# A change to a kernel

A Trainium2 kernel in Tile for eight cores. Each change is traced through the code before it is run; then its result is given, and at the end why.

## The reference

~~~python
import numpy as np
import jax
import jax.numpy as jnp
def _softmax(x, axis=-1):
    return jax.nn.softmax(x, axis=axis)
def _gelu(x):
    return jax.nn.gelu(x, approximate=True)
def _silu(x):
    return jax.nn.silu(x)
def _sigmoid(x):
    return jax.nn.sigmoid(x)
def _layernorm(x, axis=-1, eps=1e-05):
    m = jnp.mean(x, axis=axis, keepdims=True)
    v = jnp.var(x, axis=axis, keepdims=True)
    return (x - m) / jnp.sqrt(v + eps)
def _scatter_add(tgt, idx, src, axis=0):
    return tgt.at[idx].add(src)
def _segment_sum(src, seg, n):
    return jax.ops.segment_sum(src, seg, n)
kernel_name = 'mk_sandwich_d1_jaxref_r2_cc0a2e'
def setup_float32(seed: int=0):
    np.random.seed(seed)
    _w = jnp.asarray
    def _L0_attn_setup():
        import jax, jax.numpy as jnp
        import numpy as np
        B, S, D = (8, 1024, 512)
        key = jax.random.key(0)
        x = jax.random.normal(key, (B, S, D), dtype=jnp.float32)
        return {'x': x}
    _L0_attn_in = _L0_attn_setup()
    def _L0_ffn_setup():
        import jax, jax.numpy as jnp
        import numpy as np
        NUM_EXPERTS = 8
        TOP_K = 2
        D_MODEL = 512
        EXPERT_CAP = 256
        B, S = (4, 1024)
        key = jax.random.key(0)
        ks = jax.random.split(key, 4)
        scale = 1.0 / np.sqrt(D_MODEL)
        x = jax.random.normal(ks[0], (B, S, D_MODEL), dtype=jnp.float32)
        gate_w = jax.random.normal(ks[1], (D_MODEL, NUM_EXPERTS), dtype=jnp.float32) * scale
        w1 = jax.random.normal(ks[2], (NUM_EXPERTS, D_MODEL, EXPERT_CAP), dtype=jnp.float32) * scale
        b1 = jnp.zeros((NUM_EXPERTS, EXPERT_CAP), dtype=jnp.float32)
        w2 = jax.random.normal(ks[3], (NUM_EXPERTS, EXPERT_CAP, D_MODEL), dtype=jnp.float32) * (1.0 / np.sqrt(EXPERT_CAP))
        b2 = jnp.zeros((NUM_EXPERTS, D_MODEL), dtype=jnp.float32)
        return {'x': x, 'gate_w': gate_w, 'w1': w1, 'b1': b1, 'w2': w2, 'b2': b2}
    _L0_ffn_in = _L0_ffn_setup()
    _d = {'L0_attn_x': _L0_attn_in['x'], 'L0_ffn_gate_w': _L0_ffn_in['gate_w'], 'L0_ffn_w1': _L0_ffn_in['w1'], 'L0_ffn_b1': _L0_ffn_in['b1'], 'L0_ffn_w2': _L0_ffn_in['w2'], 'L0_ffn_b2': _L0_ffn_in['b2']}
    _x0 = _d['L0_attn_x']
    _d['L0_attn_x'] = jax.random.normal(jax.random.fold_in(jax.random.key(0), 1), (8, 1024, 512), dtype=_x0.dtype)
    del _x0
    return _d
def reference_float32(L0_attn_x, L0_ffn_gate_w, L0_ffn_w1, L0_ffn_b1, L0_ffn_w2, L0_ffn_b2):
    def _L0_attn_ref(x):
        import jax, jax.numpy as jnp
        import numpy as np
        B, S, D = (8, 1024, 512)
        scores = jnp.einsum('bid,bjd->bij', x, x)
        attn = jax.nn.softmax(scores, axis=1)
        context = jnp.einsum('bij,bjd->bid', attn, x)
        return context
    def _L0_ffn_ref(x, gate_w, w1, b1, w2, b2):
        import jax, jax.numpy as jnp
        import numpy as np
        NUM_EXPERTS = 8
        TOP_K = 2
        D_MODEL = 512
        EXPERT_CAP = 256
        B, S = (4, 1024)
        Bx, Sx, D = x.shape
        xt = x.reshape(-1, D)
        gates = jax.nn.softmax(xt @ gate_w, axis=-1)
        topk_g, topk_i = jax.lax.top_k(gates, TOP_K)
        tok_w = topk_g.sum(axis=-1)
        sel = (topk_i[:, :, None] == jnp.arange(NUM_EXPERTS)[None, None, :]).any(axis=1)
        h = jax.nn.gelu(jnp.einsum('nd,edh->enh', xt, w1) + b1[:, None, :], approximate=False)
        y = jnp.einsum('enh,ehd->end', h, w2) + b2[:, None, :]
        out = jnp.einsum('end,ne,n->nd', y, sel.astype(x.dtype), tok_w)
        return out.reshape(Bx, Sx, D)
    x = L0_attn_x
    x = x + _layernorm(_L0_attn_ref(_layernorm(x, axis=-1)), axis=-1)
    x = x + _layernorm(_L0_ffn_ref(_layernorm(x, axis=-1), L0_ffn_gate_w, L0_ffn_w1, L0_ffn_b1, L0_ffn_w2, L0_ffn_b2), axis=-1)
    return x
_drawn_inputs = setup_float32
def setup_float32(seed=0):
    import zlib
    import numpy as np
    out = dict(_drawn_inputs(seed))
    spreads = {'L0_ffn_b1': (0.0, 0.1), 'L0_ffn_b2': (0.0, 0.1)}
    factors = {}
    for name, (base, spread) in spreads.items():
        noise = np.random.default_rng([zlib.crc32(name.encode()), seed]).standard_normal(out[name].shape)
        drawn = base * np.exp(spread * noise) if base else spread * noise
        out[name] = jnp.asarray(drawn.astype(out[name].dtype))
    for name, factor in factors.items():
        out[name] = (out[name] * factor).astype(out[name].dtype)
    return out
def setup_inputs():
    return {k: jnp.asarray(v).astype(jnp.bfloat16) for k, v in setup_float32(0).items()}
def reference(**inputs):
    out = reference_float32(**{k: v.astype(jnp.float32) for k, v in inputs.items()})
    return jax.tree.map(lambda v: v.astype(jnp.bfloat16), out)
~~~

## The kernel

This version passes the check below.

~~~python
import math
import concourse.bass as bass
from concourse import mybir
from concourse.libnrt import (
    PhysicalAddress,
    get_dma_mask_from_physical,
    logical_to_physical_core_id,
)
from concourse.masks import make_identity
ACT = mybir.ActivationFunctionType
ALU = mybir.AluOpType
AX = mybir.AxisListType
BF = mybir.dt.bfloat16
F32 = mybir.dt.float32
EPS = 1e-5
def input_shard_spec():
    return {"L0_attn_x": (("core_a", "core_b", "hbm"), None, None)}
def kernel(tc, ins, outs):
    nc = tc.nc
    x, gw = ins["L0_attn_x"], ins["L0_ffn_gate_w"]
    w1, b1, w2, b2 = ins["L0_ffn_w1"], ins["L0_ffn_b1"], ins["L0_ffn_w2"], ins["L0_ffn_b2"]
    out = outs[0]
    V, A, G, T = nc.vector, nc.scalar, nc.gpsimd, nc.tensor
    NT = 8
    with (
        tc.tile_pool(name="const", bufs=1) as cp,
        tc.tile_pool(name="big", bufs=1) as bp,
        tc.tile_pool(name="work", bufs=3) as wp,
        tc.tile_pool(name="small", bufs=8) as sp,
        tc.psum_pool(name="ps2", bufs=2) as ps2,
        tc.psum_pool(name="ps1", bufs=2) as ps1,
    ):
        recv = bp.tile([128, 7, NT, 512], BF, name="recv")
        xs = bp.tile([128, NT, 512], BF, name="xs")
        for t in range(NT):
            nc.sync.dma_start(out=xs[:, t, :], in_=x[0, t * 128:(t + 1) * 128, :])
        w1s = bp.tile([128, 8, 4, 256], BF, name="w1s")
        w2s = bp.tile([128, 8, 2, 512], BF, name="w2s")
        gws = cp.tile([128, 4, 8], BF, name="gws")
        b1s = cp.tile([128, 8, 2], BF, name="b1s")
        b1f = cp.tile([128, 8, 2], F32, name="b1f")
        b2s = cp.tile([8, 512], BF, name="b2s")
        with nc.allow_non_contiguous_dma("small weights"):
            A.dma_start(out=gws[:], in_=gw.rearrange("(k p) e -> p k e", p=128))
            A.dma_start(out=b1s[:], in_=b1.rearrange("e (c p) -> p e c", p=128))
        A.dma_start(out=b2s[:], in_=b2[:, :])
        for e in range(8):
            A.dma_start(out=w1s[:, e], in_=w1[e].rearrange("(k p) h -> p k h", p=128))
            A.dma_start(out=w2s[:, e], in_=w2[e].rearrange("(c p) d -> p c d", p=128))
        V.tensor_copy(b1f[:], b1s[:])
        ident = cp.tile([128, 128], BF, name="ident")
        make_identity(nc, ident[:])
        neg_half = cp.tile([128, 8], F32, name="neg_half")
        G.memset(neg_half[:], -0.5)
        esel = cp.tile([8, 8, 128], BF, name="esel")
        V.tensor_copy(esel[:], ident[0:8, 0:8].unsqueeze(2).to_broadcast([8, 8, 128]))
        def stats(src):
            st = sp.tile([128, 6], F32, name="st")
            mv = sp.tile([128, 2], F32, name="mv")
            V.bn_stats(st[:], src)
            V.bn_aggr(mv[:], st[:])
            return mv
        def rstd_of(var):
            ve = sp.tile([128, 1], F32, name="ve")
            r = sp.tile([128, 1], F32, name="r")
            V.tensor_scalar(ve[:], var, EPS, None, ALU.add)
            G.tensor_tensor(r[:], ve[:], neg_half[:, 0:1], ALU.pow)
            return r
        xnT = bp.tile([128, 4, 1024], BF, name="xnT")
        P = bp.tile([128, NT, 1024], BF, name="P")
        vhi = bp.tile([128, NT, 512], BF, name="vhi")
        vlo = bp.tile([128, NT, 512], BF, name="vlo")
        x1 = bp.tile([128, NT, 512], F32, name="x1")
        xtT, ob = xnT, vhi
        mvs, rs = [], []
        for t in range(NT):
            mv = cp.tile([128, 2], F32, name=f"mv0_{t}")
            st = sp.tile([128, 6], F32, name="st")
            V.bn_stats(st[:], xs[:, t, :])
            V.bn_aggr(mv[:], st[:])
            ve = sp.tile([128, 1], F32, name="ve")
            r = cp.tile([128, 1], F32, name=f"r0_{t}")
            V.tensor_scalar(ve[:], mv[:, 1:2], EPS, None, ALU.add)
            G.tensor_tensor(r[:], ve[:], neg_half[:, 0:1], ALU.pow)
            mvs.append(mv)
            rs.append(r)
            xn = wp.tile([128, 512], BF, name="xn")
            V.tensor_scalar(xn[:], xs[:, t, :], mv[:, 0:1], r[:], ALU.subtract, ALU.mult)
            tp = ps1.tile([128, 4, 128], BF, name="tp")
            for k in range(4):
                T.transpose(tp[:, k, :], xn[:, k * 128:(k + 1) * 128], ident[:])
            A.copy(xnT[:, :, t * 128:(t + 1) * 128], tp[:])
        for j in range(NT):
            s = ps2.tile([128, 1024], F32, name="s")
            for h in range(2):
                for k in range(4):
                    T.matmul(s[:, h * 512:(h + 1) * 512], lhsT=xnT[:, k, j * 128:(j + 1) * 128],
                             rhs=xnT[:, k, h * 512:(h + 1) * 512], start=(k == 0), stop=(k == 3))
            nm = sp.tile([128, 1], F32, name="nm")
            V.reduce_max(nm[:], s[:], axis=AX.X, negate=True)
            sm = sp.tile([128, 1], F32, name="sm")
            A.activation(P[:, j, :], s[:], ACT.Exp, bias=nm[:], accum_out=sm[:])
            a = sp.tile([128, 1], F32, name="a")
            V.reciprocal(a[:], sm[:])
            V.tensor_mul(a[:], a[:], rs[j][:])
            v32 = wp.tile([128, 512], F32, name="v32")
            V.tensor_scalar(v32[:], xs[:, j, :], mvs[j][:, 0:1], a[:], ALU.subtract, ALU.mult)
            V.tensor_copy(vhi[:, j, :], v32[:])
            G.tensor_tensor(vlo[:, j, :], v32[:], vhi[:, j, :], ALU.subtract)
        crs = []
        sels, tws = [], []
        selT = cp.tile([8, 1024], BF, name="selT")
        for i in range(NT):
            c = ps1.tile([128, 512], F32, name="c")
            sl = slice(i * 128, (i + 1) * 128)
            for j in range(NT):
                T.matmul(c[:], lhsT=P[:, j, sl], rhs=vhi[:, j, :], start=(j == 0), stop=False)
            T.matmul(c[:], lhsT=P[:, i, sl], rhs=vlo[:, i, :], start=False, stop=True)
            mv = stats(c[:])
            r = rstd_of(mv[:, 1:2])
            V.scalar_tensor_tensor(x1[:, i, :], c[:], r[:], xs[:, i, :], ALU.mult, ALU.add)
            cr = cp.tile([128, 1], F32, name=f"cr{i}")
            V.tensor_mul(cr[:], mv[:, 0:1], r[:])
            crs.append(cr)
            mv2 = stats(x1[:, i, :])
            r2 = rstd_of(mv2[:, 1:2])
            xt32 = wp.tile([128, 512], F32, name="xt32")
            xth = wp.tile([128, 512], BF, name="xth")
            xtl = wp.tile([128, 512], BF, name="xtl")
            V.tensor_scalar(xt32[:], x1[:, i, :], mv2[:, 0:1], r2[:], ALU.subtract, ALU.mult)
            A.copy(xth[:], xt32[:])
            G.tensor_tensor(xtl[:], xt32[:], xth[:], ALU.subtract)
            tp = ps1.tile([128, 4, 128], BF, name="tp")
            for k in range(4):
                T.transpose(tp[:, k, :], xth[:, k * 128:(k + 1) * 128], ident[:])
            A.copy(xtT[:, :, sl], tp[:])
            tpl = ps1.tile([128, 4, 128], BF, name="tp")
            for k in range(4):
                T.transpose(tpl[:, k, :], xtl[:, k * 128:(k + 1) * 128], ident[:])
            xtlT = wp.tile([128, 4, 128], BF, name="xtlT")
            A.copy(xtlT[:], tpl[:])
            lg = ps1.tile([128, 8], F32, name="c")
            for k in range(4):
                T.matmul(lg[:], lhsT=xtT[:, k, sl], rhs=gws[:, k, :], start=(k == 0), stop=False)
            for k in range(4):
                T.matmul(lg[:], lhsT=xtlT[:, k, :], rhs=gws[:, k, :], start=False, stop=(k == 3))
            lgs = sp.tile([128, 8], F32, name="lgs")
            V.tensor_copy(lgs[:], lg[:])
            mx = sp.tile([128, 8], F32, name="mx")
            V.max(mx[:], lgs[:])
            nm = sp.tile([128, 1], F32, name="nm2")
            V.tensor_scalar(nm[:], mx[:, 0:1], -1.0, None, ALU.mult)
            es = sp.tile([128, 8], F32, name="es")
            se = sp.tile([128, 1], F32, name="se")
            A.activation(es[:], mx[:], ACT.Exp, bias=nm[:], accum_out=se[:])
            V.reciprocal(se[:], se[:])
            tw = cp.tile([128, 1], F32, name=f"tw{i}")
            V.tensor_add(tw[:], es[:, 0:1], es[:, 1:2])
            V.tensor_mul(tw[:], tw[:], se[:])
            tws.append(tw)
            sel = sp.tile([128, 8], BF, name="sel")
            V.tensor_scalar(sel[:], lgs[:], mx[:, 1:2], None, ALU.is_ge)
            tps = ps1.tile([8, 128], BF, name="tp")
            T.transpose(tps[:], sel[:], ident[:])
            V.tensor_copy(selT[:, sl], tps[:])
        hT = P[:].rearrange("p e (c n) -> p e c n", c=2)
        for g in range(2):
            gs = slice(g * 512, (g + 1) * 512)
            for e in range(8):
                sb_ps = ps1.tile([128, 512], F32, name="c")
                T.matmul(sb_ps[:], lhsT=esel[:, e, :], rhs=selT[:, gs], start=True, stop=True)
                sb = wp.tile([128, 512], BF, name="sb")
                V.tensor_copy(sb[:], sb_ps[:])
                hp = ps2.tile([128, 2, 512], F32, name="s")
                for c2 in range(2):
                    for k in range(4):
                        T.matmul(hp[:, c2, :], lhsT=w1s[:, e, k, c2 * 128:(c2 + 1) * 128],
                                 rhs=xtT[:, k, gs], start=(k == 0), stop=(k == 3))
                for c2 in range(2):
                    hg = wp.tile([128, 512], BF, name="hg")
                    A.activation(hg[:], hp[:, c2, :], ACT.Gelu, bias=b1f[:, e, c2:c2 + 1])
                    V.tensor_mul(hT[:, e, c2, :], hg[:], sb[:])
            for tt in range(4):
                i = g * 4 + tt
                f = ps1.tile([128, 512], F32, name="c")
                T.matmul(f[:], lhsT=selT[:, i * 128:(i + 1) * 128], rhs=b2s[:], start=True, stop=False)
                for e in range(8):
                    for c2 in range(2):
                        T.matmul(f[:], lhsT=hT[:, e, c2, tt * 128:(tt + 1) * 128], rhs=w2s[:, e, c2, :],
                                 start=False, stop=(e == 7 and c2 == 1))
                mv = stats(f[:])
                w2q = sp.tile([128, 1], F32, name="w2q")
                V.tensor_mul(w2q[:], tws[i][:], tws[i][:])
                V.tensor_mul(w2q[:], w2q[:], mv[:, 1:2])
                r = rstd_of(w2q[:])
                V.tensor_mul(r[:], r[:], tws[i][:])
                cc = sp.tile([128, 1], F32, name="cc")
                V.scalar_tensor_tensor(cc[:], mv[:, 0:1], r[:], crs[i][:], ALU.mult, ALU.add)
                x1c = wp.tile([128, 512], F32, name="x1c")
                V.tensor_scalar(x1c[:], x1[:, i, :], cc[:], None, ALU.subtract)
                V.scalar_tensor_tensor(ob[:, i, :], f[:], r[:], x1c[:], ALU.mult, ALU.add)
        with tc.collective(replica_groups=[list(range(8))], shared_outs=[recv[:]], sems=NT) as cc:
            for arm in tc.SwitchCoreId([mybir.EngineType.Pool, mybir.EngineType.SP], n=128):
                rank = arm.logical % 8
                root = logical_to_physical_core_id(arm.logical - rank, arm.node_id_4, trn_type="TRN2")
                if rank == 0:
                    cc.wait_entry_barrier(synchronizes=[recv[:]])
                    inc = 0
                    for r in range(1, 8):
                        ph = logical_to_physical_core_id(arm.logical + r, arm.node_id_4, trn_type="TRN2")
                        inc += bin(get_dma_mask_from_physical(ph, root)).count("1")
                    for t in range(NT):
                        nc.sync.dma_start(out=out[0, t * 128:(t + 1) * 128, :], in_=ob[:, t, :])
                        cc.wait_inc(cc.sems[t], inc, acquire=[recv[:, :, t, :]])
                        nc.sync.dma_start(
                            out=out[1:8, t * 128:(t + 1) * 128, :].rearrange("r p d -> p r d"),
                            in_=recv[:, :, t, :])
                else:
                    pa = PhysicalAddress.from_phys(root, node_id=arm.node_id_4)
                    for t in range(NT):
                        cc.remote_dma(recv[:, rank - 1, t, :], ob[:, t, :], remote_sem=cc.sems[t],
                                      pid=pa.pnc, routing_id=pa.rid,
                                      dma_engine_mask=get_dma_mask_from_physical(arm.pa.phys, root))
~~~

## The check

Each version is built for the chip and then run in the instruction-level simulator with its race detector on. The run must end, and the outputs must be finite and agree with the reference within bounds. A version can fail by a data race, a semaphore race, a deadlock, NaN or inf, wrong values, a read of memory that it has not written, or a refusal by the build. The simulator fills memory that was never written with NaN and refuses most reads of bytes that still belong to an earlier tile. Tile gives a tile its slot at its first write; tiles of one tag take their slots in the order in which the code first writes them, while other ready work may be reordered; a deadlock over slots is found when the kernel is built.

## Change 1, to the kernel above

~~~diff
--- before.py
+++ after.py
@@ -1,4 +1,3 @@
-import math
 import concourse.bass as bass
 from concourse import mybir
 from concourse.libnrt import (
@@ -10,9 +9,15 @@
 ACT = mybir.ActivationFunctionType
 ALU = mybir.AluOpType
 AX = mybir.AxisListType
+ET = mybir.EngineType
 BF = mybir.dt.bfloat16
 F32 = mybir.dt.float32
+I32 = mybir.dt.int32
+U32 = mybir.dt.uint32
 EPS = 1e-5
+NE = 8
+D = 512
+NT = 8
 def input_shard_spec():
     return {"L0_attn_x": (("core_a", "core_b", "hbm"), None, None)}
 def kernel(tc, ins, outs):
@@ -20,76 +25,103 @@
     x, gw = ins["L0_attn_x"], ins["L0_ffn_gate_w"]
     w1, b1, w2, b2 = ins["L0_ffn_w1"], ins["L0_ffn_b1"], ins["L0_ffn_w2"], ins["L0_ffn_b2"]
     out = outs[0]
-    V, A, G, T = nc.vector, nc.scalar, nc.gpsimd, nc.tensor
-    NT = 8
+    V, A, G, T, S = nc.vector, nc.scalar, nc.gpsimd, nc.tensor, nc.sync
+    groups = [(0, 4), (4, 8)]
     with (
         tc.tile_pool(name="const", bufs=1) as cp,
         tc.tile_pool(name="big", bufs=1) as bp,
         tc.tile_pool(name="work", bufs=3) as wp,
-        tc.tile_pool(name="small", bufs=8) as sp,
+        tc.tile_pool(name="small", bufs=4) as sp,
+        tc.tile_pool(name="dram", bufs=1, space=bass.MemoryType.DRAM) as dp,
         tc.psum_pool(name="ps2", bufs=2) as ps2,
         tc.psum_pool(name="ps1", bufs=2) as ps1,
     ):
-        recv = bp.tile([128, 7, NT, 512], BF, name="recv")
-        xs = bp.tile([128, NT, 512], BF, name="xs")
+        recv = bp.tile([128, 7, NT, D], BF, name="recv")
+        xs = bp.tile([128, NT, D], BF, name="xs")
+        gws = cp.tile([128, 4, NE], BF, name="gws")
+        b1s = cp.tile([128, NE, 2], BF, name="b1s")
+        w1s = bp.tile([128, NE * 1024], BF, name="w1s")
+        w2s = bp.tile([128, NE * 1024], BF, name="w2s")
+        b2B = bp.tile([128, NE * D], BF, name="b2B")
         for t in range(NT):
-            nc.sync.dma_start(out=xs[:, t, :], in_=x[0, t * 128:(t + 1) * 128, :])
-        w1s = bp.tile([128, 8, 4, 256], BF, name="w1s")
-        w2s = bp.tile([128, 8, 2, 512], BF, name="w2s")
-        gws = cp.tile([128, 4, 8], BF, name="gws")
-        b1s = cp.tile([128, 8, 2], BF, name="b1s")
-        b1f = cp.tile([128, 8, 2], F32, name="b1f")
-        b2s = cp.tile([8, 512], BF, name="b2s")
+            S.dma_start(out=xs[:, t, :], in_=x[0, t * 128:(t + 1) * 128, :])
         with nc.allow_non_contiguous_dma("small weights"):
             A.dma_start(out=gws[:], in_=gw.rearrange("(k p) e -> p k e", p=128))
             A.dma_start(out=b1s[:], in_=b1.rearrange("e (c p) -> p e c", p=128))
-        A.dma_start(out=b2s[:], in_=b2[:, :])
-        for e in range(8):
-            A.dma_start(out=w1s[:, e], in_=w1[e].rearrange("(k p) h -> p k h", p=128))
-            A.dma_start(out=w2s[:, e], in_=w2[e].rearrange("(c p) d -> p c d", p=128))
-        V.tensor_copy(b1f[:], b1s[:])
+        for e in range(NE):
+            S.dma_start(out=w1s[:, e * 1024:(e + 1) * 1024].rearrange("p (k h) -> p k h", k=4),
+                        in_=w1[e].rearrange("(k p) h -> p k h", p=128))
+        for e in range(NE):
+            S.dma_start(out=w2s[:, e * 1024:(e + 1) * 1024].rearrange("p (c d) -> p c d", c=2),
+                        in_=w2[e].rearrange("(c p) d -> p c d", p=128))
+        S.dma_start(out=b2B[:], in_=b2[:, :].flatten().partition_broadcast(128))
         ident = cp.tile([128, 128], BF, name="ident")
         make_identity(nc, ident[:])
         neg_half = cp.tile([128, 8], F32, name="neg_half")
         G.memset(neg_half[:], -0.5)
-        esel = cp.tile([8, 8, 128], BF, name="esel")
-        V.tensor_copy(esel[:], ident[0:8, 0:8].unsqueeze(2).to_broadcast([8, 8, 128]))
-        def stats(src):
-            st = sp.tile([128, 6], F32, name="st")
-            mv = sp.tile([128, 2], F32, name="mv")
-            V.bn_stats(st[:], src)
-            V.bn_aggr(mv[:], st[:])
-            return mv
-        def rstd_of(var):
-            ve = sp.tile([128, 1], F32, name="ve")
-            r = sp.tile([128, 1], F32, name="r")
-            V.tensor_scalar(ve[:], var, EPS, None, ALU.add)
-            G.tensor_tensor(r[:], ve[:], neg_half[:, 0:1], ALU.pow)
-            return r
+        ones_b = cp.tile([128, 128], BF, name="ones_b")
+        G.memset(ones_b[:], 1.0)
+        upper = cp.tile([128, 128], BF, name="upper")
+        G.affine_select(upper[:], ones_b[:], pattern=[[1, 128]], compare_op=ALU.is_gt, fill=0.0,
+                        base=0, channel_multiplier=-1)
+        iota8 = cp.tile([128, NE], F32, name="iota8")
+        G.iota(iota8[:], pattern=[[1, NE]], base=0, channel_multiplier=0,
+               allow_small_or_imprecise_dtypes=True)
+        NBM = 15
+        iob = cp.tile([128, NBM, NE], F32, name="iob")
+        G.iota(iob[:], pattern=[[1, NBM], [0, NE]], base=0, channel_multiplier=0,
+               allow_small_or_imprecise_dtypes=True)
+        zer8 = cp.tile([128, NE], F32, name="zer8")
+        G.memset(zer8[:], 0.0)
+        b1f = cp.tile([128, NE * 2], F32, name="b1f")
+        V.tensor_copy(b1f[:], b1s[:].rearrange("p e c -> p (e c)"))
+        gmp = ps1.tile([128, NE], F32, name="m")
+        for k in range(4):
+            T.matmul(gmp[:], lhsT=ones_b[:], rhs=gws[:, k, :], start=(k == 0), stop=(k == 3))
+        gm = cp.tile([128, NE], F32, name="gm")
+        V.tensor_scalar(gm[:], gmp[:], 1.0 / D, None, ALU.mult)
+        gc = cp.tile([128, 4, NE], F32, name="gc")
+        V.tensor_tensor(gc[:], gws[:], gm[:].unsqueeze(1).to_broadcast([128, 4, NE]), ALU.subtract)
+        gcb = cp.tile([128, 4, 2, NE], BF, name="gcb")
+        V.tensor_copy(gcb[:, :, 0, :], gc[:])
+        V.tensor_tensor(gcb[:, :, 1, :], gc[:], gcb[:, :, 0, :], ALU.subtract)
         xnT = bp.tile([128, 4, 1024], BF, name="xnT")
         P = bp.tile([128, NT, 1024], BF, name="P")
-        vhi = bp.tile([128, NT, 512], BF, name="vhi")
-        vlo = bp.tile([128, NT, 512], BF, name="vlo")
-        x1 = bp.tile([128, NT, 512], F32, name="x1")
-        xtT, ob = xnT, vhi
-        mvs, rs = [], []
+        vhi = bp.tile([128, NT, D], BF, name="vhi")
+        x1 = bp.tile([128, NT, D], F32, name="x1")
+        xth = xnT[:].rearrange("p k (a b) -> p (k a) b", a=2)
+        ob = vhi
+        mv0 = cp.tile([128, NT, 2], F32, name="mv0")
+        r0 = cp.tile([128, NT], F32, name="r0")
+        xG = cp.tile([128, NT, NE], F32, name="xG")
+        vG = cp.tile([128, NT, 2, NE], BF, name="vG")
+        def stats(mv, src):
+            st = sp.tile([128, 6], F32, name="st")
+            V.bn_stats(st[:], src)
+            V.bn_aggr(mv, st[:])
         for t in range(NT):
-            mv = cp.tile([128, 2], F32, name=f"mv0_{t}")
-            st = sp.tile([128, 6], F32, name="st")
-            V.bn_stats(st[:], xs[:, t, :])
-            V.bn_aggr(mv[:], st[:])
+            ts = slice(t * 128, (t + 1) * 128)
+            tpx = ps1.tile([128, 4, 128], BF, name="tp")
+            for k in range(4):
+                T.transpose(tpx[:, k, :], xs[:, t, k * 128:(k + 1) * 128], ident[:])
+            xT = wp.tile([128, 4, 128], BF, name="xT")
+            A.copy(xT[:], tpx[:])
+            stats(mv0[:, t, :], xs[:, t, :])
             ve = sp.tile([128, 1], F32, name="ve")
-            r = cp.tile([128, 1], F32, name=f"r0_{t}")
-            V.tensor_scalar(ve[:], mv[:, 1:2], EPS, None, ALU.add)
-            G.tensor_tensor(r[:], ve[:], neg_half[:, 0:1], ALU.pow)
-            mvs.append(mv)
-            rs.append(r)
-            xn = wp.tile([128, 512], BF, name="xn")
-            V.tensor_scalar(xn[:], xs[:, t, :], mv[:, 0:1], r[:], ALU.subtract, ALU.mult)
+            V.tensor_scalar(ve[:], mv0[:, t, 1:2], EPS, None, ALU.add)
+            G.tensor_tensor(r0[:, t:t + 1], ve[:], neg_half[:, 0:1], ALU.pow)
+            xn = wp.tile([128, D], BF, name="xn")
+            V.tensor_scalar(xn[:], xs[:, t, :], mv0[:, t, 0:1], r0[:, t:t + 1], ALU.subtract, ALU.mult)
             tp = ps1.tile([128, 4, 128], BF, name="tp")
             for k in range(4):
                 T.transpose(tp[:, k, :], xn[:, k * 128:(k + 1) * 128], ident[:])
-            A.copy(xnT[:, :, t * 128:(t + 1) * 128], tp[:])
+            A.copy(xnT[:, :, ts], tp[:])
+            xgp = ps1.tile([128, 2, NE], F32, name="m")
+            for k in range(4):
+                T.matmul(xgp[:], lhsT=xT[:, k, :], rhs=gcb[:, k, :, :], start=(k == 0), stop=(k == 3))
+            xgh = sp.tile([128, NE], F32, name="xgh")
+            V.tensor_copy(xgh[:], xgp[:, 0, :])
+            V.tensor_tensor(xG[:, t, :], xgp[:, 1, :], xgh[:], ALU.add)
         for j in range(NT):
             s = ps2.tile([128, 1024], F32, name="s")
             for h in range(2):
@@ -102,122 +134,240 @@
             A.activation(P[:, j, :], s[:], ACT.Exp, bias=nm[:], accum_out=sm[:])
             a = sp.tile([128, 1], F32, name="a")
             V.reciprocal(a[:], sm[:])
-            V.tensor_mul(a[:], a[:], rs[j][:])
-            v32 = wp.tile([128, 512], F32, name="v32")
-            V.tensor_scalar(v32[:], xs[:, j, :], mvs[j][:, 0:1], a[:], ALU.subtract, ALU.mult)
-            V.tensor_copy(vhi[:, j, :], v32[:])
-            G.tensor_tensor(vlo[:, j, :], v32[:], vhi[:, j, :], ALU.subtract)
-        crs = []
-        sels, tws = [], []
-        selT = cp.tile([8, 1024], BF, name="selT")
-        for i in range(NT):
-            c = ps1.tile([128, 512], F32, name="c")
-            sl = slice(i * 128, (i + 1) * 128)
-            for j in range(NT):
-                T.matmul(c[:], lhsT=P[:, j, sl], rhs=vhi[:, j, :], start=(j == 0), stop=False)
-            T.matmul(c[:], lhsT=P[:, i, sl], rhs=vlo[:, i, :], start=False, stop=True)
-            mv = stats(c[:])
-            r = rstd_of(mv[:, 1:2])
-            V.scalar_tensor_tensor(x1[:, i, :], c[:], r[:], xs[:, i, :], ALU.mult, ALU.add)
-            cr = cp.tile([128, 1], F32, name=f"cr{i}")
-            V.tensor_mul(cr[:], mv[:, 0:1], r[:])
-            crs.append(cr)
-            mv2 = stats(x1[:, i, :])
-            r2 = rstd_of(mv2[:, 1:2])
-            xt32 = wp.tile([128, 512], F32, name="xt32")
-            xth = wp.tile([128, 512], BF, name="xth")
-            xtl = wp.tile([128, 512], BF, name="xtl")
-            V.tensor_scalar(xt32[:], x1[:, i, :], mv2[:, 0:1], r2[:], ALU.subtract, ALU.mult)
-            A.copy(xth[:], xt32[:])
-            G.tensor_tensor(xtl[:], xt32[:], xth[:], ALU.subtract)
-            tp = ps1.tile([128, 4, 128], BF, name="tp")
-            for k in range(4):
-                T.transpose(tp[:, k, :], xth[:, k * 128:(k + 1) * 128], ident[:])
-            A.copy(xtT[:, :, sl], tp[:])
-            tpl = ps1.tile([128, 4, 128], BF, name="tp")
-            for k in range(4):
-                T.transpose(tpl[:, k, :], xtl[:, k * 128:(k + 1) * 128], ident[:])
-            xtlT = wp.tile([128, 4, 128], BF, name="xtlT")
-            A.copy(xtlT[:], tpl[:])
-            lg = ps1.tile([128, 8], F32, name="c")
-            for k in range(4):
-                T.matmul(lg[:], lhsT=xtT[:, k, sl], rhs=gws[:, k, :], start=(k == 0), stop=False)
-            for k in range(4):
-                T.matmul(lg[:], lhsT=xtlT[:, k, :], rhs=gws[:, k, :], start=False, stop=(k == 3))
-            lgs = sp.tile([128, 8], F32, name="lgs")
-            V.tensor_copy(lgs[:], lg[:])
-            mx = sp.tile([128, 8], F32, name="mx")
-            V.max(mx[:], lgs[:])
-            nm = sp.tile([128, 1], F32, name="nm2")
-            V.tensor_scalar(nm[:], mx[:, 0:1], -1.0, None, ALU.mult)
-            es = sp.tile([128, 8], F32, name="es")
-            se = sp.tile([128, 1], F32, name="se")
-            A.activation(es[:], mx[:], ACT.Exp, bias=nm[:], accum_out=se[:])
+            V.tensor_mul(a[:], a[:], r0[:, j:j + 1])
+            V.tensor_scalar(vhi[:, j, :], xs[:, j, :], mv0[:, j, 0:1], a[:], ALU.subtract, ALU.mult)
+            vg = sp.tile([128, NE], F32, name="vg")
+            V.tensor_scalar(vg[:], xG[:, j, :], a[:], None, ALU.mult)
+            V.tensor_copy(vG[:, j, 0, :], vg[:])
+            V.tensor_tensor(vG[:, j, 1, :], vg[:], vG[:, j, 0, :], ALU.subtract)
+        crs = cp.tile([128, NT], F32, name="crs")
+        tws = cp.tile([128, NT], F32, name="tws")
+        slots = cp.tile([128, NT, 2], U32, name="slots")
+        selb = cp.tile([128, NT, NE], BF, name="selb")
+        xg, yg, CAP, NB, scat, ebase = [], [], [], [], [], []
+        for gi, (a0, a1) in enumerate(groups):
+            cap, nb = (a1 - a0) * 128, 2 * (a1 - a0) + 7
+            CAP.append(cap)
+            NB.append(nb)
+            xg.append(dp.tile([NE * cap + nb * 128, D], BF, name=f"xg{gi}"))
+            yg.append(dp.tile([NE * cap + nb * 128, D], BF, name=f"yg{gi}"))
+            scat.append([])
+            eb = cp.tile([128, NE], F32, name=f"ebase{gi}")
+            G.iota(eb[:], pattern=[[cap, NE]], base=0, channel_multiplier=0,
+                   allow_small_or_imprecise_dtypes=True)
+            ebase.append(eb)
+        def context_pair(i0):
+            gi = 0 if i0 < groups[0][1] else 1
+            g0 = groups[gi][0]
+            c = ps2.tile([128, 2, D], F32, name="s")
+            m = ps1.tile([128, 2, 2, NE], F32, name="m")
+            mv = sp.tile([128, 2, 2], F32, name="mvc")
+            for q in range(2):
+                i = i0 + q
+                sl = slice(i * 128, (i + 1) * 128)
+                for j in range(NT):
+                    T.matmul(c[:, q, :], lhsT=P[:, j, sl], rhs=vhi[:, j, :], start=(j == 0), stop=(j == NT - 1))
+                    T.matmul(m[:, q, :, :], lhsT=P[:, j, sl], rhs=vG[:, j, :, :], start=(j == 0), stop=(j == NT - 1))
+                stats(mv[:, q, :], c[:, q, :])
+            ve = sp.tile([128, 2], F32, name="ve2")
+            r = sp.tile([128, 2], F32, name="rc")
+            V.tensor_scalar(ve[:], mv[:, :, 1], EPS, None, ALU.add)
+            G.tensor_tensor(r[:], ve[:], neg_half[:, 0:2], ALU.pow)
+            lg = sp.tile([128, 2, NE], F32, name="lg")
+            mx = sp.tile([128, 2, 8], F32, name="mx")
+            ix = sp.tile([128, 2, 8], U32, name="ix")
+            for q in range(2):
+                i = i0 + q
+                V.scalar_tensor_tensor(x1[:, i, :], c[:, q, :], r[:, q:q + 1], xs[:, i, :], ALU.mult, ALU.add)
+                V.scalar_tensor_tensor(lg[:, q, :], m[:, q, 0, :], r[:, q:q + 1], xG[:, i, :], ALU.mult, ALU.add)
+                V.scalar_tensor_tensor(lg[:, q, :], m[:, q, 1, :], r[:, q:q + 1], lg[:, q, :], ALU.mult, ALU.add)
+            cr = crs[:, i0:i0 + 2]
+            V.tensor_mul(cr, mv[:, :, 0], r[:])
+            nm = sp.tile([128, 2], F32, name="nmc")
+            V.scalar_tensor_tensor(nm[:], cr, -1.0, mv0[:, i0:i0 + 2, 0], ALU.mult, ALU.subtract)
+            ss = sp.tile([128, 2], F32, name="ss")
+            for q in range(2):
+                sq = wp.tile([128, D], BF, name="sq")
+                A.activation(sq[:], x1[:, i0 + q, :], ACT.Square, bias=nm[:, q:q + 1], accum_out=ss[:, q:q + 1])
+            V.tensor_scalar(ss[:], ss[:], 1.0 / D, EPS, ALU.mult, ALU.add)
+            r2 = sp.tile([128, 2], F32, name="r2")
+            G.tensor_tensor(r2[:], ss[:], neg_half[:, 0:2], ALU.pow)
+            nb = sp.tile([128, 2], F32, name="nbc")
+            V.tensor_mul(nb[:], nm[:], r2[:])
+            for q in range(2):
+                A.activation(xth[:, i0 + q, :], x1[:, i0 + q, :], ACT.Identity, bias=nb[:, q:q + 1], scale=r2[:, q:q + 1])
+            for q in range(2):
+                V.max(mx[:, q, :], lg[:, q, :])
+                V.max_index(ix[:, q, :], mx[:, q, :], lg[:, q, :])
+            idf = sp.tile([128, 2, 2], F32, name="idf")
+            V.tensor_copy(idf[:], ix[:, :, 0:2])
+            oh = sp.tile([128, 4, NE], BF, name="oh")
+            V.tensor_tensor(oh[:], iota8[:].unsqueeze(1).to_broadcast([128, 4, NE]),
+                            idf[:].rearrange("p a b -> p (a b)").unsqueeze(2).to_broadcast([128, 4, NE]), ALU.is_equal)
+            oh4 = oh[:].rearrange("p (a b) e -> p a b e", b=2)
+            V.tensor_tensor(selb[:, i0:i0 + 2, :], oh4[:, :, 0, :], oh4[:, :, 1, :], ALU.add)
+            pre = ps1.tile([128, 2, NE], F32, name="m")
+            for q in range(2):
+                i = i0 + q
+                T.matmul(pre[:, q, :], lhsT=upper[:], rhs=selb[:, i, :], start=True, stop=(i == g0))
+                for u in range(g0, i):
+                    T.matmul(pre[:, q, :], lhsT=ones_b[:], rhs=selb[:, u, :], start=False, stop=(u == i - 1))
+            sf = sp.tile([128, 2, NE], F32, name="sf")
+            V.tensor_tensor(sf[:], pre[:], ebase[gi][:].unsqueeze(1).to_broadcast([128, 2, NE]), ALU.add)
+            pr = sp.tile([128, 2, 2, NE], F32, name="pr")
+            for q in range(2):
+                V.tensor_tensor(pr[:, q], oh4[:, q], sf[:, q, :].unsqueeze(1).to_broadcast([128, 2, NE]), ALU.mult)
+            sl2 = sp.tile([128, 4], F32, name="sl2")
+            V.reduce_sum(sl2[:], pr[:].rearrange("p a b e -> p (a b) e"), axis=AX.X)
+            V.tensor_copy(slots[:, i0:i0 + 2, :].rearrange("p a b -> p (a b)"), sl2[:])
+            for q in range(2):
+                i = i0 + q
+                for k in range(2):
+                    ins_ = G.indirect_dma_start(
+                        out=xg[gi][:, :], out_offset=bass.IndirectOffsetOnAxis(ap=slots[:, i, k:k + 1], axis=0),
+                        in_=xth[:, i, :], in_offset=None)
+                    for prev in scat[gi]:
+                        tc.declare_no_dep(ins_.ins, prev.ins, reason="scatters write disjoint rows")
+                    scat[gi].append(ins_)
+            nbl = sp.tile([128, 2], F32, name="nbl")
+            V.scalar_tensor_tensor(nbl[:], mx[:, :, 0], -1.0, r2[:], ALU.mult, ALU.mult)
+            es = sp.tile([128, 2, 8], F32, name="es")
+            se = sp.tile([128, 2], F32, name="se")
+            for q in range(2):
+                A.activation(es[:, q, :], mx[:, q, :], ACT.Exp, bias=nbl[:, q:q + 1], scale=r2[:, q:q + 1],
+                             accum_out=se[:, q:q + 1])
             V.reciprocal(se[:], se[:])
-            tw = cp.tile([128, 1], F32, name=f"tw{i}")
-            V.tensor_add(tw[:], es[:, 0:1], es[:, 1:2])
-            V.tensor_mul(tw[:], tw[:], se[:])
-            tws.append(tw)
-            sel = sp.tile([128, 8], BF, name="sel")
-            V.tensor_scalar(sel[:], lgs[:], mx[:, 1:2], None, ALU.is_ge)
-            tps = ps1.tile([8, 128], BF, name="tp")
-            T.transpose(tps[:], sel[:], ident[:])
-            V.tensor_copy(selT[:, sl], tps[:])
-        hT = P[:].rearrange("p e (c n) -> p e c n", c=2)
-        for g in range(2):
-            gs = slice(g * 512, (g + 1) * 512)
-            for e in range(8):
-                sb_ps = ps1.tile([128, 512], F32, name="c")
-                T.matmul(sb_ps[:], lhsT=esel[:, e, :], rhs=selT[:, gs], start=True, stop=True)
-                sb = wp.tile([128, 512], BF, name="sb")
-                V.tensor_copy(sb[:], sb_ps[:])
-                hp = ps2.tile([128, 2, 512], F32, name="s")
+            tw = tws[:, i0:i0 + 2]
+            V.tensor_add(tw, es[:, :, 0], es[:, :, 1])
+            V.tensor_mul(tw, tw, se[:])
+        tabs = [None, None]
+        def block_table(gi):
+            a0, a1 = groups[gi]
+            cap, nb = CAP[gi], NB[gi]
+            cnt = ps1.tile([128, NE], F32, name="m")
+            for u in range(a0, a1):
+                T.matmul(cnt[:], lhsT=ones_b[:], rhs=selb[:, u, :], start=(u == a0), stop=(u == a1 - 1))
+            ci = sp.tile([1, NE], I32, name="ci")
+            V.tensor_scalar(ci[:], cnt[0:1, :], 127.0, None, ALU.add)
+            V.tensor_scalar(ci[:], ci[:], 7, None, ALU.arith_shift_right)
+            nf = sp.tile([1, NE], F32, name="nf")
+            V.tensor_copy(nf[:], ci[:])
+            cb = sp.tile([1, NE], F32, name="cb")
+            V.tensor_tensor_scan(cb[:], nf[:], zer8[0:1, :], 0.0, ALU.add, ALU.add)
+            le = sp.tile([1, NBM, NE], F32, name="le")
+            V.tensor_tensor(le[:, 0:nb], iob[0:1, 0:nb], cb[:].unsqueeze(1).to_broadcast([1, nb, NE]), ALU.is_ge)
+            wv = sp.tile([1, NE], F32, name="wv")
+            V.tensor_scalar(wv[:], nf[:], -128.0, float(cap), ALU.mult, ALU.add)
+            eb = sp.tile([1, NBM], F32, name="eb")
+            V.reduce_sum(eb[:, 0:nb], le[:, 0:nb], axis=AX.X)
+            V.tensor_tensor(le[:, 0:nb], le[:, 0:nb], wv[:].unsqueeze(1).to_broadcast([1, nb, NE]), ALU.mult)
+            rw = sp.tile([1, NBM], F32, name="rw")
+            V.reduce_sum(rw[:, 0:nb], le[:, 0:nb], axis=AX.X)
+            tab = cp.tile([1, 4, NBM], I32, name=f"tab{gi}")
+            V.scalar_tensor_tensor(tab[:, 3, 0:nb], iob[0:1, 0:nb, 0], 128.0, rw[:, 0:nb], ALU.mult, ALU.add)
+            V.tensor_scalar(eb[:, 0:nb], eb[:, 0:nb], 7.0, None, ALU.min)
+            V.tensor_scalar(tab[:, 0, 0:nb], eb[:, 0:nb], 1024.0, None, ALU.mult)
+            V.tensor_scalar(tab[:, 1, 0:nb], eb[:, 0:nb], 512.0, None, ALU.mult)
+            V.tensor_scalar(tab[:, 2, 0:nb], eb[:, 0:nb], 2.0, None, ALU.mult)
+            tabs[gi] = tab
+        WHY = "the table is clamped where it is made"
+        def load(gi, row, b, eng, hi):
+            _, vals = nc.values_load_multi_w_load_instructions(
+                tabs[gi][0:1, row, b:b + 1], engines=[eng], min_val=0, max_val=hi,
+                skip_runtime_bounds_check_because=WHY)
+            return vals[0]
+        ystores = [[], []]
+        def ffn(gi):
+            nb = NB[gi]
+            maxrow = NE * CAP[gi] + (nb - 1) * 128
+            for b in range(nb):
+                rw = load(gi, 3, b, ET.SP, maxrow)
+                xb = wp.tile([128, D], BF, name="xb", bufs=6)
+                S.dma_start(out=xb[:], in_=xg[gi][bass.ds(rw, 128), :])
+                tp = ps1.tile([128, 4, 128], BF, name="tp")
+                for k in range(4):
+                    T.transpose(tp[:, k, :], xb[:, k * 128:(k + 1) * 128], ident[:])
+                xbT = wp.tile([128, 4, 128], BF, name="xbT")
+                A.copy(xbT[:], tp[:])
+                eo = load(gi, 0, b, ET.PE, 7 * 1024)
+                h = ps1.tile([128, 2, 128], F32, name="m")
                 for c2 in range(2):
                     for k in range(4):
-                        T.matmul(hp[:, c2, :], lhsT=w1s[:, e, k, c2 * 128:(c2 + 1) * 128],
-                                 rhs=xtT[:, k, gs], start=(k == 0), stop=(k == 3))
+                        T.matmul(h[:, c2, :], lhsT=w1s[:, bass.ds(eo + (k * 256 + c2 * 128), 128)],
+                                 rhs=xbT[:, k, :], start=(k == 0), stop=(k == 3))
+                e2 = load(gi, 2, b, ET.Activation, 14)
+                hT = wp.tile([128, 2, 128], BF, name="hT")
                 for c2 in range(2):
-                    hg = wp.tile([128, 512], BF, name="hg")
-                    A.activation(hg[:], hp[:, c2, :], ACT.Gelu, bias=b1f[:, e, c2:c2 + 1])
-                    V.tensor_mul(hT[:, e, c2, :], hg[:], sb[:])
-            for tt in range(4):
-                i = g * 4 + tt
-                f = ps1.tile([128, 512], F32, name="c")
-                T.matmul(f[:], lhsT=selT[:, i * 128:(i + 1) * 128], rhs=b2s[:], start=True, stop=False)
-                for e in range(8):
-                    for c2 in range(2):
-                        T.matmul(f[:], lhsT=hT[:, e, c2, tt * 128:(tt + 1) * 128], rhs=w2s[:, e, c2, :],
-                                 start=False, stop=(e == 7 and c2 == 1))
-                mv = stats(f[:])
-                w2q = sp.tile([128, 1], F32, name="w2q")
-                V.tensor_mul(w2q[:], tws[i][:], tws[i][:])
-                V.tensor_mul(w2q[:], w2q[:], mv[:, 1:2])
-                r = rstd_of(w2q[:])
-                V.tensor_mul(r[:], r[:], tws[i][:])
+                    A.activation(hT[:, c2, :], h[:, c2, :], ACT.Gelu, bias=b1f[:, bass.ds(e2 + c2, 1)])
+                y = ps2.tile([128, D], F32, name="s")
+                for c2 in range(2):
+                    T.matmul(y[:], lhsT=hT[:, c2, :], rhs=w2s[:, bass.ds(eo + c2 * 512, 512)],
+                             start=(c2 == 0), stop=(c2 == 1))
+                e5 = load(gi, 1, b, ET.DVE, 7 * 512)
+                ysb = wp.tile([128, D], BF, name="ysb")
+                V.tensor_tensor(ysb[:], y[:], b2B[:, bass.ds(e5, 512)], ALU.add)
+                st = S.dma_start(out=yg[gi][bass.ds(rw, 128), :], in_=ysb[:])
+                for prev in ystores[gi]:
+                    tc.declare_no_dep(st.ins, prev.ins, reason="block stores write disjoint rows")
+                ystores[gi].append(st)
+        def combine(gi):
+            for i in range(*groups[gi]):
+                ys = []
+                for k in range(2):
+                    yk = wp.tile([128, D], BF, name=f"y{k}")
+                    G.indirect_dma_start(
+                        out=yk[:], out_offset=None, in_=yg[gi][:, :],
+                        in_offset=bass.IndirectOffsetOnAxis(ap=slots[:, i, k:k + 1], axis=0))
+                    ys.append(yk)
+                f = wp.tile([128, D], F32, name="f")
+                V.tensor_add(f[:], ys[0][:], ys[1][:])
+                mv = sp.tile([128, 2], F32, name="mvf")
+                stats(mv[:], f[:])
+                q = sp.tile([128, 1], F32, name="q")
+                V.tensor_scalar(q[:], mv[:, 1:2], tws[:, i:i + 1], tws[:, i:i + 1], ALU.mult, ALU.mult)
+                V.tensor_scalar(q[:], q[:], EPS, None, ALU.add)
+                rr = sp.tile([128, 1], F32, name="rr")
+                G.tensor_tensor(rr[:], q[:], neg_half[:, 0:1], ALU.pow)
+                V.tensor_mul(rr[:], rr[:], tws[:, i:i + 1])
                 cc = sp.tile([128, 1], F32, name="cc")
-                V.scalar_tensor_tensor(cc[:], mv[:, 0:1], r[:], crs[i][:], ALU.mult, ALU.add)
-                x1c = wp.tile([128, 512], F32, name="x1c")
+                V.scalar_tensor_tensor(cc[:], mv[:, 0:1], rr[:], crs[:, i:i + 1], ALU.mult, ALU.add)
+                x1c = wp.tile([128, D], F32, name="x1c")
                 V.tensor_scalar(x1c[:], x1[:, i, :], cc[:], None, ALU.subtract)
-                V.scalar_tensor_tensor(ob[:, i, :], f[:], r[:], x1c[:], ALU.mult, ALU.add)
+                V.scalar_tensor_tensor(ob[:, i, :], f[:], rr[:], x1c[:], ALU.mult, ALU.add)
         with tc.collective(replica_groups=[list(range(8))], shared_outs=[recv[:]], sems=NT) as cc:
-            for arm in tc.SwitchCoreId([mybir.EngineType.Pool, mybir.EngineType.SP], n=128):
-                rank = arm.logical % 8
-                root = logical_to_physical_core_id(arm.logical - rank, arm.node_id_4, trn_type="TRN2")
-                if rank == 0:
-                    cc.wait_entry_barrier(synchronizes=[recv[:]])
-                    inc = 0
-                    for r in range(1, 8):
-                        ph = logical_to_physical_core_id(arm.logical + r, arm.node_id_4, trn_type="TRN2")
-                        inc += bin(get_dma_mask_from_physical(ph, root)).count("1")
-                    for t in range(NT):
-                        nc.sync.dma_start(out=out[0, t * 128:(t + 1) * 128, :], in_=ob[:, t, :])
-                        cc.wait_inc(cc.sems[t], inc, acquire=[recv[:, :, t, :]])
-                        nc.sync.dma_start(
-                            out=out[1:8, t * 128:(t + 1) * 128, :].rearrange("r p d -> p r d"),
-                            in_=recv[:, :, t, :])
-                else:
-                    pa = PhysicalAddress.from_phys(root, node_id=arm.node_id_4)
-                    for t in range(NT):
-                        cc.remote_dma(recv[:, rank - 1, t, :], ob[:, t, :], remote_sem=cc.sems[t],
-                                      pid=pa.pnc, routing_id=pa.rid,
-                                      dma_engine_mask=get_dma_mask_from_physical(arm.pa.phys, root))
+            def send(tiles):
+                for arm in tc.SwitchCoreId([ET.Pool, ET.SP], n=128):
+                    rank = arm.logical % 8
+                    root = logical_to_physical_core_id(arm.logical - rank, arm.node_id_4, trn_type="TRN2")
+                    if rank == 0:
+                        if tiles[0] == 0:
+                            cc.wait_entry_barrier(synchronizes=[recv[:]])
+                        inc = 0
+                        for r in range(1, 8):
+                            ph = logical_to_physical_core_id(arm.logical + r, arm.node_id_4, trn_type="TRN2")
+                            inc += bin(get_dma_mask_from_physical(ph, root)).count("1")
+                        for t in tiles:
+                            S.dma_start(out=out[0, t * 128:(t + 1) * 128, :], in_=ob[:, t, :])
+                            cc.wait_inc(cc.sems[t], inc, acquire=[recv[:, :, t, :]])
+                            S.dma_start(
+                                out=out[1:8, t * 128:(t + 1) * 128, :].rearrange("r p d -> p r d"),
+                                in_=recv[:, :, t, :])
+                    else:
+                        pa = PhysicalAddress.from_phys(root, node_id=arm.node_id_4)
+                        for t in tiles:
+                            cc.remote_dma(recv[:, rank - 1, t, :], ob[:, t, :], remote_sem=cc.sems[t],
+                                          pid=pa.pnc, routing_id=pa.rid,
+                                          dma_engine_mask=get_dma_mask_from_physical(arm.pa.phys, root))
+            context_pair(0)
+            context_pair(2)
+            block_table(0)
+            context_pair(4)
+            context_pair(6)
+            block_table(1)
+            ffn(0)
+            combine(0)
+            ffn(1)
+            send(range(0, 4))
+            combine(1)
+            for t in range(4, 8):
+                send([t])
~~~

### Trace

1. Hunks in order.
- Imports and constants: `ET`, `I32`, `U32`, `NE`, `D`, `NT`.
- Pools: `small` goes from 8 to 4 bufs, and a DRAM pool `dp` is new.
- Weights: flat `w1s` and `w2s`, broadcast `b2B`. `b2s`, `esel` and `vlo` go.
- Constants: `ones_b`, `upper`, `iota8`, `iob`, `zer8`, and the centred gate `gcb`.
- Token loop: `xT` and `xG` are added, PSUM tag `m` replaces `c`.
- Score loop: `vG` is added and the low part of the value is dropped.
- `context_pair`: context, logits, top 2, slots, scatters into `xg`.
- `block_table`, `ffn` and `combine`: register-indexed blocks of 128 rows and a gather from `yg`.
- `send`: the collective arms are split by tile.

2. PSUM space. `ps2` tag `s` is at most [128,1024] F32, 2 banks × 2 bufs = 4. `ps1` has `m` (one bank) and `tp` (one bank), × 2 = 4. The total is 8 of 8, so it fits.

3. SBUF space.
- `big`: recv 57344, xs 8192, w1s and w2s 32768, b2B 8192, xnT 8192, P 16384, vhi 8192, x1 16384 = 155648 bytes.
- `work`: xT, xn, sq, xbT, ysb, y0 and y1 at 1024, hT 512, f and x1c at 2048 = 11776, × 3 = 35328. xb adds 6 × 1024, giving 41472.
- `small`, padded to 32: 26 tags of 32, 8 of 64, pr 128, le 480 = 1952, × 4 = 7808.
- `const`: 3232.
- The sum is 208160 against about 212,800 usable, so about 4,650 bytes remain.

4. Do accumulation groups break each other? In `context_pair`, `c[:, q, :]` takes its own bank per q. `m[:, q, :, :]` puts both q in one bank, but q=0 runs j=0..7 to its stop before q=1 starts. The Trainium skill's PSUM page says the start flag clears bits over the bank and leaves data, so the finished q=0 sums stay. `pre` and `h` also finish one group before starting the next. `c` and `m` interleave in different banks. No fault here.

5. Operand legality. `V.tensor_tensor(xG[:, t, :], xgp[:, 1, :], xgh[:], ALU.add)` has one PSUM input, since `xgh` was copied out first. The two `lg` operations take one PSUM tensor each. GpSimd touches only SBUF tiles and DRAM. `ci` is an int32 shift of an integer value. The pointer scalars in `q` are both F32. These hold.

6. Are the mathematics kept? `gc` subtracts the gate's column mean, so a constant added to a token drops out of the logits. Then `lg = xG + r*(m0 + m1)`, with r2 applied inside `Exp`. `nm = -cr - mean(x)` is the negated mean of the stored x1, and `ss/D + EPS` is its variance plus eps. In `combine`, tw²·var+eps and `cc = mean·rr + cr` follow the earlier form. The dropped `vlo` costs bf16 rounding of the context only, while logits use the high and low parts in `vG`. Values for real tokens look right.

7. Slots. `upper` keeps 1 where column > partition, so the first matmul counts earlier tokens of the tile and `ones_b` adds earlier tiles u from g0. For i=0 only the first matmul runs. For i=3 three more follow, with stop at u=2. Row = e·512 + rank, rank ≤ 511. The two picks of a token name different experts, so scatters hit distinct rows, as `declare_no_dep` claims. Whether the builder still orders a later reader behind every exempted write is not printed.

8. Block table. `nf = ceil(count/128)` and `cb` is its running sum. Take counts near 128 for eight experts, say 120, 140, 128, and so on. With nf = 1, 2, 1, block 0 has row 0. Block 1 is past cb[0]=1, so rw = 512−128 = 384 and row = 128+384 = 512, expert 1. Block 2 has row 640. Block 14, beyond the total, has all eight `le` set: row = 4096 + (14−total)·128, expert clamped to 7. Maximum blocks for 1024 picks are 8+7 = 15 = nb. Rows remain within 4096+1920 = 6016. Bounds hold.

9. Who writes the rows that `ffn` reads? `S.dma_start(out=xb[:], in_=xg[gi][bass.ds(rw, 128), :])` always takes 128 rows. The only writers of `xg` are the scatters, exactly 1024 rows per group. All 15 blocks read 15·128 = 1920 rows, all distinct by step 8. So 896 of the rows read were never written, whatever the routing: tails such as rows 120..127 of expert 0, and the whole spare area from row 4096 when the total is below 15. No memset or DMA fills `xg`.

10. Where do those bytes go? The simulator fills never-written memory with NaN, so the load into `xb` reads NaN rows. `T.transpose(tp[:, k, :], xb..., ident[:])` would move them into columns of `xbT`, and `h`, `Gelu`, `y` and `ysb` would take them along. If the transpose only moves data, token n's column stays in column n of `h` and row n of `y`, and `combine` gathers only real slots, so the final output could stay finite. The Trainium skill's TensorE page describes a transpose as a matmul with identity and transpose mode on; it does not say how NaN behaves. If products were formed, 0·NaN would spoil real tokens of the same block as well. In either case NaN is met on the way, in a DMA load.

11. Remaining: aliases. `xth` lies over `xnT`, whose last readers are the score matmuls traced before. `ob = vhi` is written in `combine(0)` after every context matmul. Both are tracked tiles. Gathers name only `slots` rows, and block stores covered those rows.

12. Register offsets. `eo` ≤ 7168, plus 3·256+128+128 gives 8192 for `w1s`; for `w2s` 7168+512+512 = 8192; `e5` ≤ 3584+512 = 4096; `e2+1` ≤ 15 of 16. All are inside.

13. Collective. `send(range(0, 4))` holds the entry barrier on rank 0, later calls skip it. Peers send tiles 0–3 before `combine(1)` and need nothing from rank 0's later work. Each `cc.sems[t]` is waited on once with the same `inc`. No cycle shows.

14. Weighing. The one certain departure is step 9: 896 never-written rows per group are loaded and computed on. It is confined to padding rows if the transpose moves data without products, which leaves a chance that only finite outputs are checked. Under the printed rules, NaN fill and NaN on the way, a failure is forecast at the first block with a tail or spare row, as NaN rather than as a refused SBUF read. Ordering behind the exempted writes is a weaker, second risk.

Verdict before the run: it produces NaN or inf (chance of passing: 35 in 100).

### Result

The version produced NaN or inf.

~~~text
concourse.bass_interp.WorkerFailure: Worker process crashed during simulation: 1 (exit code 1), 2 (exit code 1), 3 (exit code 1), 4 (exit code 1), 5 (exit code 1), 6 (exit code 1), 7 (exit code 1), 8 (exit code 1)
Worker 1 raised bass_rust.NonfiniteError: xg0_591 has 63488 nan elements, 96.875%
(The other workers' errors are in this exception's `raised`, and on stderr.)
~~~

## Trying a fix

Step 9 found it: xg0 is xg[0], and worker 1's 63488 NaN elements are 124 rows of 512, 96.875% of one 128-row load into xb. Only four rows had scattered tokens. Finite padding must be in xg before the block loads; yg's gathered rows are all stored.

~~~diff
--- before.py
+++ after.py
@@ -74,4 +74,6 @@
         zer8 = cp.tile([128, NE], F32, name="zer8")
         G.memset(zer8[:], 0.0)
+        zrow = cp.tile([128, D], BF, name="zrow")
+        G.memset(zrow[:], 0.0)
         b1f = cp.tile([128, NE * 2], F32, name="b1f")
         V.tensor_copy(b1f[:], b1s[:].rearrange("p e c -> p (e c)"))
@@ -153,4 +155,7 @@
             yg.append(dp.tile([NE * cap + nb * 128, D], BF, name=f"yg{gi}"))
             scat.append([])
+            nfill = (NE * cap + nb * 128) // 128
+            S.dma_start(out=xg[gi][:, :].rearrange("(n p) d -> p n d", p=128),
+                        in_=zrow[:].unsqueeze(1).to_broadcast([128, nfill, D]))
             eb = cp.tile([128, NE], F32, name=f"ebase{gi}")
             G.iota(eb[:], pattern=[[cap, NE]], base=0, channel_multiplier=0,
~~~

Each fill writes all 47 · 128 = 6016 rows, so every block load finds zeros or a token, and padding stays finite. The zero tile takes 1024 of the about 4,650 spare bytes. The risks are the scatters' order behind the fill, with dependencies between scatters exempted, loads that miss a scatter, and a gather check that looks at all of yg. These weigh moderately. Chance of passing: 70 in 100.

The patched version passed the check.

The pass confirms that defined rows in `xg` end the failure, and none of the named risks showed; the patched version was not run on a chip. The patch cures the fault. It adds an order: scatters must follow a fill of 6016 rows per group, though the blocks read 1920. Filling, once `block_table` has run, just the rows that its table names would write less, but would need its own ordering against the scatters.

## Why change 1 failed

The rule is the check's own: memory that was never written holds NaN, and a load of it counts even where the result is later dropped. Before the change `ffn`'s input came from `xtT` and `selT`, tiles written in full, so no padding rows existed.

Padding row n becomes column n of `xbT`, column n of `h` and row n of `y`, provided the transpose only moves data, so no real token takes it in. On a chip those rows would hold whatever that memory held before. Under the same proviso it is computed and dropped; if the transpose formed products, bytes that read as NaN would reach real tokens there too.

The trace in hindsight. The forecast was right. Step 9 decided it, and its count holds, as do the 208160 bytes of step 3 and the row formulas of step 8. One phrase of step 9 is false: the unwritten rows read do not take in "the whole spare area from row 4096". That area has 1920 rows, and (15−total)·128 of them are read, at most 7·128 = 896, since the total is at least 8.

The result settles step 14's doubt whether NaN in padding rows counts: it does, and the report names the buffer in DRAM. Step 10's question whether a transpose spreads NaN to real tokens stays open; it was not run. The second, weaker risk, ordering behind the writes exempted by `declare_no_dep`, rested on unprinted builder behaviour; the patched version keeps those lines and passed the simulator.

To carry over. When a change packs rows by data-dependent scatter into a buffer and then reads it in fixed blocks, count rows written against rows read and find who fills the padding before the first block load.
